# A change to a kernel

A Trainium2 kernel in raw Bass. Each change is traced through the code before it is run; then its result is given, and at the end why.

## The inputs

From the reference program:

~~~python
kernel_name = 'mk_gnn_ffn_d2_gnn_r32_83e154'
~~~

The reference program's inputs, by name, type and shape:

~~~text
x: float32 [3125, 256]
src: int32 [53125]
dst: int32 [53125]
edge_attr_32: float32 [53125, 32]
L0_gnn_Wq: float32 [256, 256]
L0_gnn_bq: float32 [256]
L0_gnn_Wk: float32 [256, 256]
L0_gnn_bk: float32 [256]
L0_gnn_Wv: float32 [256, 256]
L0_gnn_bv: float32 [256]
L0_gnn_Wo: float32 [256, 256]
L0_gnn_bo: float32 [256]
L0_ffn_Wr: float32 [256, 8]
L0_ffn_br: float32 [8]
L0_ffn_ln_g: float32 [8, 256]
L0_ffn_ln_b: float32 [8, 256]
L0_ffn_W1: float32 [8, 256, 1024]
L0_ffn_b1: float32 [8, 1024]
L0_ffn_W2: float32 [8, 1024, 256]
L0_ffn_b2: float32 [8, 256]
L1_gnn_W0: float32 [256, 256]
L1_gnn_a_src0: float32 [4, 64]
L1_gnn_a_dst0: float32 [4, 64]
L1_gnn_b0: float32 [256]
L1_gnn_W1: float32 [256, 256]
L1_gnn_a_src1: float32 [4, 64]
L1_gnn_a_dst1: float32 [4, 64]
L1_gnn_b1: float32 [256]
L1_ffn_sW1: float32 [256, 256]
L1_ffn_sb1: float32 [256]
L1_ffn_sW2: float32 [256, 128]
L1_ffn_sb2: float32 [128]
L1_ffn_sW3: float32 [128, 256]
L1_ffn_sb3: float32 [256]
L1_ffn_eW1: float32 [4, 256, 128]
L1_ffn_eb1: float32 [4, 128]
L1_ffn_eW2: float32 [4, 128, 64]
L1_ffn_eb2: float32 [4, 64]
L1_ffn_eW3: float32 [4, 64, 256]
L1_ffn_eb3: float32 [4, 256]
L1_ffn_gW: float32 [256, 4]
L1_ffn_gb: float32 [4]
~~~

## The kernel

This version passes the check below. Parts that the changes do not touch are left out, as marked.

~~~python
import concourse.bass as bass
from concourse import mybir
from contextlib import ExitStack
import numpy as np
F32, BF16, F16, I32 = mybir.dt.float32, mybir.dt.bfloat16, mybir.dt.float16, mybir.dt.int32
ALU, ACT, AX = mybir.AluOpType, mybir.ActivationFunctionType, mybir.AxisListType
P = 128
N_NODES, N_EDGES = 3125, 53125
NT = -(-N_NODES // P)
NPAD = NT * P
# ... lines 11 to 16 stand in the diff
CHAINS = 8
# ... lines 18 to 26 stand in the diff
    return (t + (1 if t >= DUMMY // P else 0)) * P
MANY_SEMS = 100
class Mem:
    past = []
# ... lines 31 to 42 left out
    def sb(self, name, shape, dt=F32):
        return self.stack.enter_context(self.nc.sbuf_tensor(f"{self.name}_{name}", shape, dt))
    def ps(self, name, shape, dt=F32):
# ... lines 46 to 92 left out
    full = EROWS - 1
# ... lines 94 to 174 left out
def build_neighbour_table(nc, c, g, x_in=None, x_rows=None):
    XC = EX * CHAINS
    with Mem(nc, f"ix{g.name}") as m:
        oh_lo = m.sb("oh_lo", [P, EU, XC, P], BF16)
        oh_hi = m.sb("oh_hi", [P, EU, XC, NT], BF16)
        zeros = m.sb("zeros", [P, WIN], BF16)
# ... lines 181 to 187 stand in the diff
                              g.lo_c[:, bass.ds(u, 1), :, :].rearrange("p a x q -> p (a x q)").unsqueeze(2).to_broadcast([P, XC, P]),
                              c.iota_b[:, :].unsqueeze(1).to_broadcast([P, XC, P]), ALU.is_equal).then_inc(done, 1)
            eng.tensor_tensor(oh_hi[:, bass.ds(u, 1), :, :].rearrange("p a t l -> p (a t) l"),
                              g.hi_c[:, bass.ds(u, 1), :, :].rearrange("p a x q -> p (a x q)").unsqueeze(2).to_broadcast([P, XC, NT]),
                              c.iota_b[:, 0:NT].unsqueeze(1).to_broadcast([P, XC, NT]), ALU.is_equal).then_inc(done, 1)
        with Mem(nc, f"ixa{g.name}") as a:
# ... lines 194 to 196 left out
            counts = a.sb("counts", [P, XC, NT])
# ... lines 198 to 200 left out
            within = a.sb("within", [P, NT])
# ... lines 202 to 206 left out
            oh_lane = a.sb("oh_lane", [P, NT, P], BF16)
            oh_tile = a.sb("oh_tile", [P, NT, NT])
# ... lines 209 to 215 stand in the diff
                                   "based", "halved", "lanes_set"))
            with nc.Block() as block:
                @block.vector
                def _(dve):
                    n = [0]
                    def step(ins):
                        n[0] += 1
                        ins.then_inc(chain, 1)
                        dve.wait_ge(chain, n[0])
# ... lines 225 to 256 left out
                    dve.tensor_reduce(sdeg[:, :], by_tile[:, :, :].rearrange("p s t -> p t s"), AX.X, ALU.max).then_inc(maxed, 1)
                    dve.tensor_tensor(oh_lane[:, :, :], rank_f[:, 0, :].unsqueeze(2).to_broadcast([P, NT, P]),
                                      c.iota_f[:, 0:P].unsqueeze(1).to_broadcast([P, NT, P]), ALU.is_equal).then_inc(valued, 1)
# ... lines 260 to 279 stand in the diff
                    step(dve.tensor_tensor(start[:, :, :], start[:, :, :], fixed[:, :, 0, :], ALU.subtract))
                @block.gpsimd
                def _(pool):
                    pool.memset(start[:, 0, :], 0.0).then_inc(started, 1)
                    pool.wait_ge(counted, 1)
# ... lines 285 to 331 left out
            snap = b.sb("snap", [P, EX, CHAINS, NT], F16)
# ... lines 333 to 456 left out
        with Mem(nc, f"ixc{g.name}") as d:
            window = d.ps("window", [P, WIN])
            RING = 8
            BATCH = 16
            oh_l = [d.sb(f"oh_l{k}", [P, P], F16) for k in range(RING)]
            oh_p = [d.sb(f"oh_p{k}", [P, P], F16) for k in range(RING)]
            oh_c = [d.sb(f"oh_c{k}", [P, WIN], F16) for k in range(RING)]
# ... lines 464 to 471 stand in the diff
                x_loaded = [d.sem(f"x_loaded{k}") for k in range(2)]
            counted, signed, tiled, tiles_out = (d.sem(x) for x in ("counted", "signed", "tiled", "tiles_out"))
            seq, made, valued, summed, stored = (d.sem(x) for x in ("seq", "made", "valued", "summed", "stored"))
            at_tile = lambda n, r: place[:, :, :, :, :].rearrange("p u x q r -> p (u x q) r")[:, bass.ds(n, 1), r:r + 1].rearrange("p a r -> p (a r)")
            values = g.val_c[:, :, :, :].rearrange("p u x q -> p (u x q)")
            max_w = MAX_WIN
# ... lines 478 to 486 stand in the diff
                        dve.tensor_copy(row_f[:, 0, :], g.order[:, :]).then_inc(row_known, 1)
                        dve.wait_ge(row_known, 1)
                        dve.tensor_scalar(row_f[:, 1, :], row_f[:, 0, :], float(DUMMY + P), -float(P), ALU.is_ge, ALU.mult).then_inc(row_known, 1)
                        dve.wait_ge(row_known, 2)
                        dve.tensor_tensor(row_f[:, 0, :], row_f[:, 0, :], row_f[:, 1, :], ALU.add).then_inc(row_known, 1)
# ... lines 492 to 494 left out
                    with dve.Fori(0, wins) as w:
                        dve.wait_ge(seq, w + 2)
                        dve.sem_inc(g.passed, 1)
                        with dve.Fori(0, ETILES // BATCH) as i:
                            for k in range(BATCH):
                                n = w * ETILES + i * BATCH + k
                                dve.wait_ge(summed, n + 1)
                                dve.tensor_scalar(oh_l[k % RING][:, :], c.iota_h[:, 0:P], at_tile(i * BATCH + k, 1), None, ALU.is_equal).then_inc(made, 1)
                                dve.tensor_scalar(oh_c[k % RING][:, :], c.iota_h[:, :], at_tile(i * BATCH + k, 0), None, ALU.is_equal).then_inc(made, 1)
                        dve.wait_ge(summed, w * ETILES + (ETILES + RING))
# ... lines 505 to 548 stand in the diff
                        with act.Fori(0, ETILES // BATCH) as i:
                            for k in range(BATCH):
                                n = w * ETILES + i * BATCH + k
                                act.wait_ge(made, n * 2 + 2)
                                act.activation(oh_p[k % RING][:, :], oh_l[k % RING][:, :], ACT.Copy,
                                               scale=values[:, bass.ds(i * BATCH + k, 1)]).then_inc(valued, 1)
# ... lines 555 to 570 left out
                def _(sp):
                    sp.sem_inc(stored, 16)
                    sp.wait_ge(g.windows_known, 1)
                    wins = sp.value_load(n_win[0:1, 0:1], min_val=1, max_val=max_w)
# ... lines 575 to 586 stand in the diff
EPS = 1e-5
def each_tile(eng, body, peel=1):
    with eng.Fori(0, (NT - peel) // 2) as i:
# ... lines 590 to 630 left out
def project(nc, c, name, weights, bias, n_out, banks, a=None, norm=None, take_dve=None, store=None, n_stores=0, load=None,
            scatter=None):
    with Mem(nc, name) as m:
        rows = m.sb("rows", [P, 2, D])
        a_t = m.sb("a_t", [P, 2, KC, P])
        turn = m.ps("turn", [P, 2, 512])
        prod = m.ps("prod", [P, 2, banks, 512])
        per = n_out // banks
        loaded = [m.sem(f"loaded{k}") for k in range(NT // GROUP)]
        tiles_in, staged, turned, copied, multiplied, taken, stored = (
            m.sem(s) for s in ("tiles_in", "staged", "turned", "copied", "mult", "taken", "stored"))
# ... lines 642 to 650 left out
        with nc.Block(no_gpsimd_drain=True) as block:
# ... lines 652 to 713 left out
            def _(dve):
                dve.sem_inc(taken, 2)
                def tile(t, s):
                    if norm is not None and not (isinstance(t, int) and t + 2 >= NT):
                        stage(dve, t + 2, s)
                    dve.wait_ge(multiplied, t + 3)
                    take_dve(dve, t, prod[:, s, :, :]).then_inc(taken, 1)
                if norm is not None:
# ... lines 722 to 728 stand in the diff
    v0 = D + h if qk else 0
    act_rounds = ROUNDS // 2 if qk else 0
    dve_rounds = ROUNDS - act_rounds
    early = GROUP if qk else NT
    groups = NT // GROUP
    with Mem(nc, name) as m:
        rows = m.sb("rows", [P, SLOTS, ROUNDS, width])
        acc = m.sb("acc", [P, NT, h, av])
# ... lines 737 to 743 stand in the diff
        part = m.ps("part", [P, SLOTS, 512])
        prod = m.sb("prod", [P, ROUNDS, D + h]) if qk else m.sb("prod", [P, ROUNDS, h])
        bias_bc = None if qk else m.sb("bias_bc", [P, D])
        idx_in = [m.sem(f"idx_in{k}") for k in range(SLOTS)]
        gathered = [m.sem(f"gathered{k}") for k in range(SLOTS)]
        (own_in, own_rest, chunk_ready, multiplied, summed, maxed, shifted, exped, weighted, act_weighted, peaked, kept, part_sum,
         rescaled, added, state_set, normed, scattered, passed, biased, gelued, bias_in, tiles_in, den) = (
            m.sem(s) for s in ("own_in", "own_rest", "chunk_ready", "multiplied", "summed", "maxed", "shifted",
                               "exped", "weighted", "act_weighted", "peaked", "kept", "part_sum", "rescaled", "added", "state_set",
# ... lines 753 to 786 stand in the diff
                def gather_own(ts, sem):
# ... lines 788 to 810 stand in the diff
                    pool.indirect_dma_start(out=out_table, out_offset=bass.IndirectOffsetOnAxis(ap=g.order[:, t:t + 1], axis=0),
                                            in_=own[:, t, 0:D], in_offset=None).then_inc(scattered, 16)
                if out_table is not None:
                    pool.wait_ge(scattered, 16 * NT)
            @block.vector
            def _(dve):
# ... lines 817 to 833 left out
                dve.wait_ge(tiles_in, 16)
                dve.sem_inc(weighted, SLOTS)
# ... lines 836 to 877 stand in the diff
                    dve.tensor_tensor(a, a, wv[:, k, ROUNDS, :, dh:dh + 1].to_broadcast([P, h, av]), ALU.mult).then_inc(rescaled, 1)
                def accumulate(k, n, t):
                    a = acc[:, bass.ds(t, 1), :, :].rearrange("p a h f -> p (a h f)")
# ... lines 881 to 911 stand in the diff
                    accumulate(SLOTS - 1 - back, last + (2 - back), t_back)
                dve.wait_ge(added, last + 3)
                dve.tensor_scalar(recip[:, 0, :, :], acc[:, :, :, dh], 1.0e-30, None, ALU.max).then_inc(den, 1)
# ... lines 915 to 919 left out
                for k in range(groups):
                    part_t = slice(GROUP * k, GROUP * (k + 1))
                    dve.tensor_tensor(own[:, part_t, 0:D].rearrange("p t (h d) -> p t h d", d=dh), acc[:, part_t, :, 0:dh],
                                      recip[:, 1, part_t, :].unsqueeze(3).to_broadcast([P, GROUP, h, dh]), ALU.mult).then_inc(normed, 1)
                    if not qk:
                        dve.wait_ge(normed, k + 1)
                        dve.tensor_tensor(own[:, part_t, 0:D], own[:, part_t, 0:D], bias_bc[:, :].unsqueeze(1).to_broadcast([P, GROUP, D]),
                                          ALU.add).then_inc(biased, 1)
# ... lines 928 to 945 stand in the diff
                        out = own[:, GROUP * k:GROUP * (k + 1), 0:D]
                        act.activation(out, out, ACT.Gelu).then_inc(gelued, 1)
# ... lines 948 to 962 stand in the diff
    t = GROUP * k
    s = t + (1 if t >= DUMMY // P else 0)
    return slice(s, s + GROUP)
NE, HID = 8, 1024
# ... lines 967 to 969 left out
SLOT_COLS = 60
# ... lines 971 to 993 left out
        counts_ps, before_ps = m.ps("counts", [P, 512]), m.ps("before", [P, 512])
        cum = m.sb("cum", [P, NE, NT + 1])
# ... lines 996 to 1004 left out
        past = m.sb("past", [P, SLOT_COLS, NE])
        exp_f = m.sb("exp_f", [P, SLOT_COLS])
        chain, ready, expd, summed, made, placed = (m.sem(x) for x in ("chain", "ready", "expd", "summed", "made", "placed"))
# ... lines 1008 to 1019 left out
                def step(ins):
                    n[0] += 1
                    ins.then_inc(chain, 1)
                    dve.wait_ge(chain, n[0])
# ... lines 1024 to 1089 left out
        x_in = m.sb("x_in", [P, D])
# ... lines 1091 to 1098 left out
        def first_tile(eng, e, least=0):
# ... lines 1100 to 1206 left out
    of = lambda k: slice(GROUP * k, GROUP * (k + 1))
# ... lines 1208 to 1210 left out
        rows, a_t = m.sb("rows", [P, GROUP, D]), m.sb("a_t", [P, 2, KC, P])
# ... lines 1212 to 1214 left out
        turn, prod = m.ps("turn", [P, 2, 512]), m.ps("prod", [P, 2, 512])
        arrived = [m.sem(f"arrived{k}") for k in range(groups)]
        (w_turned, w_copied, w_mult, extended, added, counted, averaged, rooted, inverted, normed, turned, copied, multiplied, taken, stored) = (
            m.sem(s) for s in ("w_turned", "w_copied", "w_mult", "extended", "added", "counted", "averaged", "rooted", "inverted", "normed",
                               "turned", "copied", "multiplied", "taken", "stored"))
# ... lines 1220 to 1317 left out
GW = D + 2 * GH
QH = 8
QW = D + QH
KVW = QW + D
E2, SH2, EH1, EH2 = 4, 128, 128, 64
def finish(nc, c, x, own, gw, gb, w, out, out_row):
    groups, TURNS = NT // GROUP, ((0, 1), (2, 3), (4,))
    UP, DOWN = KC + E2, 1 + E2 // 2
    of = lambda k: slice(GROUP * k, GROUP * (k + 1))
    with Mem(nc, "f") as m:
# ... lines 1328 to 1336 left out
        rows = m.sb("rows", [P, GROUP, D])
        x_t = m.sb("x_t", [P, 2, GROUP, KC, P])
        raw, gates = m.sb("raw", [P, GROUP, E2]), m.sb("gates", [P, GROUP, 8])
        peak, total = m.sb("peak", [P, GROUP]), m.sb("total", [P, GROUP])
# ... lines 1341 to 1355 left out
            m.sem(s) for s in ("loads", "built", "summed", "counted", "averaged", "rooted", "inverted", "normed", "turned", "copied", "gated", "taken",
                               "chain", "shifted", "exped", "parted", "shared", "weights",
                               "w_turned", "w_copied", "up1", "act1", "up2", "weighed", "act2", "scaled", "down", "added", "written"))
        with nc.Block(no_gpsimd_drain=True) as block:
# ... lines 1360 to 1517 left out
            def _(dve):
                n = [0]
                def step(ins):
                    n[0] += 1
                    ins.then_inc(chain, 1)
                    dve.wait_ge(chain, n[0])
# ... lines 1524 to 1591 left out
                for t in range(NT):
# ... lines 1593 to 1600 left out
                    ahead, later = k + 1 < groups, k + 2 < groups
# ... lines 1602 to 1619 left out
def program(nc, a, out):
    Mem.past.clear()
    dram = lambda name, shape, dt=F32: nc.dram_tensor(name, shape, dt, kind="Internal").ap()
# ... lines 1623 to 1631 stand in the diff
        graphs = []
# ... lines 1633 to 1642 stand in the diff
        q_rows, kv_rows, att_rows = dram("q_rows", (TABLE_ROWS, QW)), dram("kv_rows", (TABLE_ROWS, KVW)), dram("attended_rows", (TABLE_ROWS, D))
        h_rows = [dram(f"h_rows{i}", (TABLE_ROWS, GW)) for i in range(2)]
        y_rows = dram("y_rows", (MAX_SLOT_TILES + 1, P, D))
        x_rows = dram("x_rows", (P, NT, D))
        by_half = lambda v: v.rearrange("(k p) n -> p k n", p=P)
        one_row = lambda v: v.rearrange("(o n) -> o n", o=1)
        with Mem(nc, "edges") as e:
# ... lines 1650 to 1653 left out
            with Mem(nc, "qkv") as q:
                x_all = q.sb("x_all", [P, NT, D])
                qkv_w, qkv_b = q.sb("w", [P, KC, 3 * D]), q.sb("bias", [P, 3 * D])
                x_loaded, w_ready = [q.sem(f"x_loaded{k}") for k in range(NT // GROUP)], q.sem("w_ready")
# ... lines 1658 to 1678 left out
            weights_in = first.sem("weights_in")
# ... lines 1680 to 1689 left out
                own = p.sb("own", [P, NT, QW])
# ... lines 1691 to 1713 left out
    of = lambda k: slice(GROUP * k, GROUP * (k + 1))
# ... lines 1715 to 1720 left out
        rows, a_t = m.sb("rows", [P, 2 * GROUP, D]), m.sb("a_t", [P, 2, KC, P])
        turn, prod = m.ps("turn", [P, 2, 512]), m.ps("prod", [P, 2, 2, 512])
# ... lines 1723 to 1727 left out
        (cleared, lowered, filled, counted, averaged, rooted, inverted, normed, turned, copied, multiplied, taken, stored) = (
            m.sem(s) for s in ("cleared", "lowered", "filled", "counted", "averaged", "rooted", "inverted", "normed", "turned", "copied",
                               "multiplied", "taken", "stored"))
# ... lines 1731 to 1846 left out
    of = lambda k: slice(GROUP * k, GROUP * (k + 1))
# ... lines 1848 to 1856 left out
        prod = m.ps("prod", [P, GROUP, 512])
        scores = m.ps("scores", [P, 512])
        loaded = [m.sem(f"loaded{k}") for k in range(groups)]
        row_known, biased, turned, copied, used, added, scored, stored = (
            m.sem(s) for s in ("row_known", "biased", "turned", "copied", "used", "added", "scored", "stored"))
        counted, averaged, rooted, inverted, normed = ([m.sem(f"{s}{i}") for i in range(2)] for s in ("counted", "averaged", "rooted", "inverted", "normed"))
# ... lines 1863 to 2008 left out
    for name, full in ARRAYS.items():
# ... lines 2010 to 2020 left out
~~~

## The check

Each version is built for the chip and then run in the instruction-level simulator with its race detector on. The run must end, and the outputs must be finite and agree with the reference within bounds. A version can fail by a data race, a semaphore race, a deadlock, NaN or inf, wrong values, a read of memory that it has not written, or a refusal by the build. The simulator fills memory that was never written with NaN and refuses most reads of bytes that still belong to an earlier tile.

## Change 1, to the kernel above

~~~diff
--- before.py
+++ after.py
@@ -11,6 +11,7 @@
 DUMMY = 15 * P
 TABLE_ROWS = NPAD + P
 ROUNDS = 4
+TAIL_ROUNDS = ROUNDS // 2
 ROWE = 512
 EROWS = -(-N_EDGES // ROWE)
 EX = ROWE // P
@@ -18,9 +19,14 @@
 EU = EROWS // CHAINS
 ETILES = EROWS * EX
 WIN = 512
-MAX_CHUNKS = (N_EDGES + 3 * NT + 4 * NT) // ROUNDS + 1
-MAX_WIN = -(-MAX_CHUNKS * ROUNDS // WIN)
-MAX_CHUNKS = MAX_WIN * WIN // ROUNDS
+SLOTS = 4
+TAIL = 32
+SPARE = ROUNDS * (SLOTS - 1)
+MAX_WIN = -(-(N_EDGES + 3 * NT + SPARE) // WIN)
+MAX_COLS = MAX_WIN * WIN
+MAX_CHUNKS = MAX_COLS // ROUNDS
+MIN_FULL = (N_EDGES // P - 3 * NT) // ROUNDS
+MAX_FULL = MAX_CHUNKS - TAIL - SLOTS
 KEY_PAD = 4095
 RMAX = bass.bass_isa.ReduceOp.max
 def table_row(t):
@@ -181,7 +187,8 @@
         place = m.sb("place", [P, EU, EX, CHAINS, 2])
         start = m.sb("start", [P, XC, NT])
         fixed = m.sb("fixed", [P, XC, 2, NT], F16)
-        cum = m.sb("cum", [P, NT + 1])
+        cum = m.sb("cum", [P, 3, NT + 1])
+        rounds_f = m.sb("rounds_f", [P, 2, NT])
         ohs, cleared = m.sem("ohs"), m.sem("cleared")
         def one_hots(eng, u, done):
             eng.tensor_tensor(oh_lo[:, bass.ds(u, 1), :, :].rearrange("p a t l -> p (a t) l"),
@@ -209,7 +216,7 @@
             oh_val = a.sb("oh_val", [P, 2, NT, NT], BF16)
             by_tile = a.sb("by_tile", [P, NT, NT])
             sdeg, mdeg = a.sb("sdeg", [P, NT]), a.sb("mdeg", [P, NT])
-            ch_i, ch_f = a.sb("ch_i", [P, NT], I32), a.sb("ch_f", [P, NT])
+            rounds_i = a.sb("rounds_i", [P, 4, NT], I32)
             base_of = a.sb("base_of", [P, NT])
             chain, counted, classed, class_sums, laned, valued, sums, maxed, started, based, halved, lanes_set = (
                 a.sem(x) for x in ("chain", "counted", "classed", "class_sums", "laned", "valued", "sums", "maxed", "started",
@@ -260,20 +267,25 @@
                     dve.tensor_tensor(oh_val[:, 0, :, :], oh_tile[:, :, :], c.tile_row[:, :].unsqueeze(2).to_broadcast([P, NT, NT]), ALU.mult).then_inc(valued, 1)
                     dve.tensor_scalar(oh_val[:, 1, :, :], oh_tile[:, :, :], c.lane_f[:, 0:1], None, ALU.mult).then_inc(valued, 1)
                     dve.wait_ge(maxed, 2)
-                    step(dve.tensor_scalar(ch_f[:, :], mdeg[:, :], float(ROUNDS - 1), float(ROUNDS), ALU.add, ALU.max))
-                    step(dve.tensor_copy(ch_i[:, :], ch_f[:, :]))
-                    step(dve.tensor_single_scalar(ch_i[:, :], ch_i[:, :], 2, ALU.logical_shift_right))
-                    step(dve.tensor_copy(ch_f[:, :], ch_i[:, :]))
-                    step(dve.memset(cum[:, 0:1], 0.0))
-                    step(dve.tensor_tensor_scan(cum[:, 1:NT + 1], c.ones[:, 0:NT], ch_f[:, :], 0.0, ALU.mult, ALU.add))
-                    step(dve.tensor_copy(g.first_chunk[:, :], cum[:, :]))
+                    step(dve.tensor_scalar(rounds_i[:, 3, :], mdeg[:, :], 1.0, 2.0, ALU.add, ALU.max))
+                    step(dve.tensor_single_scalar(rounds_i[:, 0, :], rounds_i[:, 3, :], 1, ALU.logical_shift_right))
+                    step(dve.tensor_copy(within[:, :], rounds_i[:, 0, :]))
+                    step(dve.memset(cum[:, :, 0:1], 0.0))
+                    step(dve.tensor_tensor_scan(cum[:, 0, 1:NT + 1], c.ones[:, 0:NT], within[:, :], 0.0, ALU.mult, ALU.add))
                     step(dve.tensor_tensor(by_tile[:, :, :], oh_tile[:, :, :],
-                                           cum[:, 0:NT].unsqueeze(1).to_broadcast([P, NT, NT]), ALU.mult))
+                                           cum[:, 0, 0:NT].unsqueeze(1).to_broadcast([P, NT, NT]), ALU.mult))
                     step(dve.tensor_reduce(base_of[:, :], by_tile[:, :, :], AX.X, ALU.add))
-                    step(dve.tensor_scalar(base_of[:, :], base_of[:, :], float(ROUNDS), None, ALU.mult))
+                    step(dve.tensor_scalar(base_of[:, :], base_of[:, :], 2.0, None, ALU.mult))
                     dve.wait_ge(started, XC)
                     dve.tensor_tensor(start[:, :, :], start[:, :, :],
                                       base_of[:, :].unsqueeze(1).to_broadcast([P, XC, NT]), ALU.add).then_inc(based, 1)
+                    step(dve.tensor_single_scalar(rounds_i[:, 1, :], rounds_i[:, 0, :], 1, ALU.logical_shift_right))
+                    step(dve.tensor_single_scalar(rounds_i[:, 2, :], rounds_i[:, 0, :], 1, ALU.bitwise_and))
+                    step(dve.tensor_copy(rounds_f[:, :, :], rounds_i[:, 1:3, :]))
+                    for k in (1, 2):
+                        step(dve.tensor_tensor_scan(cum[:, k, 1:NT + 1], c.ones[:, 0:NT], rounds_f[:, k - 1, :], 0.0, ALU.mult, ALU.add))
+                    step(dve.tensor_copy(g.counts[:, 0:1], cum[:, 1, NT:NT + 1]))
+                    step(dve.tensor_scalar(g.counts[:, 1:2], cum[:, 2, NT:NT + 1], 1.0, None, ALU.max))
                     dve.wait_ge(sums, 1)
                     step(dve.tensor_copy(g.order[:, :], order_ps[:, :]))
                     dve.wait_ge(halved, 1)
@@ -464,8 +476,9 @@
             table_i = d.sb("table_i", [P, WIN], I32)
             n_win = d.sb("n_win", [P, 1], I32)
             CPL = MAX_CHUNKS // P
-            chunk_f, tile_f, tile_i = d.sb("chunk_f", [P, CPL]), d.sb("tile_f", [P, CPL]), d.sb("tile_i", [P, CPL], I32)
-            ahead = d.sb("ahead", [P, NT, CPL])
+            LISTED = CPL + TAIL
+            chunk_f, tile_f, tile_i = d.sb("chunk_f", [P, CPL]), d.sb("tile_f", [P, 2, LISTED]), d.sb("tile_i", [P, 2, LISTED], I32)
+            ahead = d.sb("ahead", [P, NT, 2, LISTED])
             if x_in is not None:
                 x_ordered, row_f, row_i = d.sb("x_ordered", [P, 2 * GROUP, D]), d.sb("row_f", [P, 2, NT]), d.sb("row_i", [P, NT], I32)
                 row_known, pad_cleared, x_stored = (d.sem(x) for x in ("row_known", "pad_cleared", "x_stored"))
@@ -478,9 +491,9 @@
             with nc.Block() as block:
                 @block.vector
                 def _(dve):
-                    dve.tensor_single_scalar(n_win[:, :], g.first_chunk[:, NT:NT + 1], WIN // ROUNDS - 1, ALU.add).then_inc(seq, 1)
+                    dve.tensor_scalar(n_win[:, :], cum[:, 0, NT:NT + 1], 2.0, float(SPARE + WIN - 1), ALU.mult, ALU.add).then_inc(seq, 1)
                     dve.wait_ge(seq, 1)
-                    dve.tensor_single_scalar(n_win[:, :], n_win[:, :], 7, ALU.logical_shift_right).then_inc(seq, 1)
+                    dve.tensor_single_scalar(n_win[:, :], n_win[:, :], 9, ALU.logical_shift_right).then_inc(seq, 1)
                     dve.wait_ge(seq, 2)
                     dve.sem_inc(g.windows_known, 1)
                     if x_in is not None:
@@ -505,44 +518,43 @@
                         dve.wait_ge(stored, w * 16 + 16)
                         dve.tensor_scalar(table_i[:, :], window[:, :], float(DUMMY), None, ALU.add).then_inc(g.window_ready, 1)
                         dve.tensor_scalar(place[:, :, :, :, 0], place[:, :, :, :, 0], -float(WIN), None, ALU.add).then_inc(seq, 1)
-                    dve.wait_ge(counted, 8)
-                    dve.tensor_scalar(tile_f[:, :], tile_f[:, :], 0.5, NT / 2, ALU.mult, ALU.add).then_inc(tiled, 1)
-                    dve.wait_ge(tiled, 1)
-                    dve.tensor_scalar(tile_f[:, :], tile_f[:, :], float(NT - 1), None, ALU.min).then_inc(tiled, 1)
-                    dve.wait_ge(tiled, 2)
-                    dve.tensor_copy(tile_i[:, :], tile_f[:, :]).then_inc(tiled, 1)
+                    dve.wait_ge(counted, 13)
+                    tile, col = tile_f[:, 0, :], tile_f[:, 1, :]
+                    dve.tensor_scalar(tile, tile, 0.5, NT / 2, ALU.mult, ALU.add).then_inc(tiled, 1)
+                    dve.scalar_tensor_tensor(col[:, 0:CPL], chunk_f[:, :], float(ROUNDS), col[:, 0:CPL], ALU.mult, ALU.add).then_inc(tiled, 1)
+                    dve.tensor_tensor(col[:, CPL:LISTED], col[:, CPL:LISTED], c.iota_f[:, 0:TAIL], ALU.add).then_inc(tiled, 1)
+                    dve.wait_ge(tiled, 3)
+                    dve.tensor_scalar(tile_i[:, 0, :], tile, float(NT - 1), None, ALU.min).then_inc(tiled, 1)
+                    dve.tensor_tensor(tile_i[:, 1, 0:CPL], col[:, 0:CPL], cum[:, 2, NT:NT + 1].to_broadcast([P, CPL]), ALU.add).then_inc(tiled, 1)
+                    dve.tensor_tensor(col[:, CPL:LISTED], col[:, CPL:LISTED], cum[:, 1, NT:NT + 1].to_broadcast([P, TAIL]), ALU.add).then_inc(tiled, 1)
+                    dve.wait_ge(tiled, 6)
+                    dve.tensor_scalar(tile_i[:, 1, CPL:LISTED], col[:, CPL:LISTED], 2.0, None, ALU.mult).then_inc(tiled, 1)
                 @block.gpsimd
                 def _(pool):
+                    def past(out, at, of):
+                        n = out.shape[-1]
+                        pool.tensor_tensor(out, at.unsqueeze(1).to_broadcast([P, NT, n]), of.unsqueeze(2).to_broadcast([P, NT, n]), ALU.subtract).then_inc(counted, 1)
+                    def counting(row, of):
+                        n = row.shape[-1]
+                        pool.tensor_tensor(row, row, of.unsqueeze(2).to_broadcast([P, NT, n]), ALU.mult).then_inc(counted, 1)
                     pool.iota(chunk_f[:, :], pattern=[[1, CPL]], base=0, channel_multiplier=CPL,
                               allow_small_or_imprecise_dtypes=True).then_inc(counted, 1)
                     pool.wait_ge(counted, 1)
-                    pool.tensor_tensor(ahead[:, :, :], chunk_f[:, :].unsqueeze(1).to_broadcast([P, NT, CPL]),
-                                       cum[:, 1:NT + 1].unsqueeze(2).to_broadcast([P, NT, CPL]), ALU.subtract).then_inc(counted, 1)
+                    for r in range(2):
+                        past(ahead[:, :, r, 0:CPL], chunk_f[:, :], cum[:, 1, 1:NT + 1])
+                        past(ahead[:, :, r, CPL:LISTED], c.iota_f[:, 0:TAIL], cum[:, 2, 1 - r:NT + 1 - r])
                     pool.wait_ge(signed, 1)
+                    counting(ahead[:, :, 1, 0:CPL], rounds_f[:, 1, :])
+                    counting(ahead[:, :, 1, CPL:LISTED], rounds_f[:, 0, :])
+                    pool.wait_ge(counted, 7)
                     for k, (n, other) in enumerate(((12, 12), (6, 6), (3, 3), (1, 1), (1, 2))):
-                        pool.tensor_tensor(ahead[:, 0:n, :], ahead[:, 0:n, :], ahead[:, other:other + n, :], ALU.add).then_inc(counted, 1)
-                        pool.wait_ge(counted, k + 3)
-                    pool.tensor_tensor(tile_f[:, :], ahead[:, 0, :], ahead[:, NT - 1, :], ALU.add).then_inc(counted, 1)
-                    if x_in is not None:
-                        pool.wait_ge(row_known, 4)
-                        for k in range(NT // GROUP):
-                            first = GROUP * (k % 2)
-                            if k >= 2:
-                                pool.wait_ge(x_stored, 16 * (k - 1))
-                            if k == NT // GROUP - 1:
-                                pool.memset(x_ordered[:, first + GROUP - 1, :], 0.0).then_inc(pad_cleared, 1)
-                                pool.wait_ge(pad_cleared, 1)
-                            for t in range(GROUP * k, GROUP * (k + 1)):
-                                n = P if t < NT - 1 else N_NODES - (NT - 1) * P
-                                pool.indirect_dma_start(out=x_ordered[0:n, first + t % GROUP, :], out_offset=None, in_=x_in,
-                                                        in_offset=bass.IndirectOffsetOnAxis(ap=row_i[0:n, t:t + 1], axis=0)).then_inc(x_loaded[k % 2], 16)
-                            pool.wait_ge(x_loaded[k % 2], 16 * GROUP * (k // 2 + 1))
-                            pool.dma_start(x_rows[:, GROUP * k:GROUP * (k + 1), :], x_ordered[:, first:first + GROUP, :]).then_inc(x_stored, 16)
-                        pool.wait_ge(x_stored, 16 * (NT // GROUP))
+                        pool.tensor_tensor(ahead[:, 0:n, :, :], ahead[:, 0:n, :, :], ahead[:, other:other + n, :, :], ALU.add).then_inc(counted, 1)
+                        pool.wait_ge(counted, k + 8)
+                    pool.tensor_tensor(tile_f[:, :, :], ahead[:, 0, :, :], ahead[:, NT - 1, :, :], ALU.add).then_inc(counted, 1)
                 @block.scalar
                 def _(act):
-                    act.wait_ge(counted, 2)
-                    act.activation(ahead[:, :, :], ahead[:, :, :], ACT.Sign, bias=c.ones[:, 0:1], scale=2.0).then_inc(signed, 1)
+                    act.wait_ge(counted, 5)
+                    act.activation(ahead[:, :, :, :], ahead[:, :, :, :], ACT.Sign, bias=c.ones[:, 0:1], scale=2.0).then_inc(signed, 1)
                     act.wait_ge(g.windows_known, 1)
                     wins = act.value_load(n_win[0:1, 0:1], min_val=1, max_val=max_w)
                     with act.Fori(0, wins) as w:
@@ -575,12 +587,15 @@
                     with sp.Fori(0, wins) as w:
                         sp.wait_ge(g.window_ready, w + 2)
                         sp.sem_inc(g.passed, 1)
-                        sp.dma_start(g.neighbours[bass.ds(w, 1), :, :].rearrange("a p c -> (a p) c"), table_i[:, :]).then_inc(stored, 16)
-                    sp.wait_ge(tiled, 3)
-                    sp.dma_start(g.tile_of.rearrange("(p n) -> p n", p=P), tile_i[:, :]).then_inc(tiles_out, 16)
+                        sp.dma_start(g.neighbours[:, bass.ds(w * WIN, WIN)], table_i[:, :]).then_inc(stored, 16)
+                    sp.wait_ge(tiled, 7)
+                    sp.dma_start(g.tile_of.rearrange("r (p n) -> p r n", p=P), tile_i[:, :, 0:CPL]).then_inc(tiles_out, 16)
+                    full = sp.value_load(g.counts[0:1, 0:1], min_val=MIN_FULL, max_val=MAX_FULL)
+                    sp.wait_ge(tiles_out, 16)
+                    sp.dma_start(g.tile_of[:, bass.ds((full + (SLOTS - 1)) // SLOTS * SLOTS, TAIL)].unsqueeze(0), tile_i[0:1, :, CPL:LISTED]).then_inc(tiles_out, 16)
                     sp.wait_ge(stored, 16 * wins + 16)
                     sp.sem_inc(g.passed, 1)
-                    sp.wait_ge(tiles_out, 16)
+                    sp.wait_ge(tiles_out, 32)
 D = 256
 KC = D // P
 GROUP = 5
@@ -722,7 +737,6 @@
                     for t in range(2):
                         stage(dve, t, t)
                 each_tile(dve, tile, peel=3)
-SLOTS = 4
 def attend(nc, c, g, name, heads, own, own_table, table, width, out_table, qk, bias_row=None, begin=None):
     h, dh = heads, D // heads
     av = dh + 1
@@ -737,7 +751,7 @@
         peak = m.sb("peak", [P, NT, h])
         new_peak = m.sb("new_peak", [P, SLOTS, 1, h])
         idx = m.sb("idx", [P, SLOTS, ROUNDS], I32)
-        tile_of = m.sb("tile_of", [1, MAX_CHUNKS], I32)
+        tile_of = m.sb("tile_of", [2, MAX_CHUNKS], I32)
         score = m.sb("score", [P, SLOTS, ROUNDS + 1, h])
         wv = m.sb("wv", [P, SLOTS, ROUNDS + 1, h, av])
         recip = m.sb("recip", [P, 2, NT, h])
@@ -753,34 +767,36 @@
                                "normed", "scattered", "passed", "biased", "gelued", "bias_in", "tiles_in", "den"))
         vectors_cleared = m.sem("vectors_cleared") if begin is not None else None
         def blocks_of(eng):
-            total = eng.value_load(g.first_chunk[0:1, NT:NT + 1], min_val=NT, max_val=MAX_CHUNKS)
-            return eng.snap((total + (SLOTS - 1)) // SLOTS)
+            full = eng.value_load(g.counts[0:1, 0:1], min_val=MIN_FULL, max_val=MAX_FULL)
+            tails = eng.value_load(g.counts[0:1, 1:2], min_val=1, max_val=NT)
+            full = eng.snap((full + (SLOTS - 1)) // SLOTS)
+            return full, eng.snap(full + (tails + (SLOTS - 1)) // SLOTS)
         with nc.Block(no_gpsimd_drain=True) as block:
             @block.sync
             def _(sp):
-                def load_idx(j, k):
-                    sp.dma_start(idx[:, k, :], g.neighbours[bass.ds(j // (WIN // ROUNDS), 1), :, bass.ds((j % (WIN // ROUNDS)) * ROUNDS, ROUNDS)]
-                                 .rearrange("a p c -> (a p) c")).then_inc(idx_in[k], 16)
+                def load_idx(col, k):
+                    sp.dma_start(idx[:, k, :], g.neighbours[:, bass.ds(col, ROUNDS)]).then_inc(idx_in[k], 16)
+                def col_of(j):
+                    return sp.value_load(tile_of[1:2, bass.ds(j, 1)], min_val=0, max_val=MAX_COLS - ROUNDS)
                 for k in range(SLOTS):
-                    load_idx(k, k)
-                sp.dma_start(tile_of[:, :], g.tile_of.rearrange("(a n) -> a n", a=1)).then_inc(tiles_in, 16)
+                    load_idx(k * ROUNDS, k)
+                sp.dma_start(tile_of[:, :], g.tile_of).then_inc(tiles_in, 16)
                 if not qk:
                     sp.dma_start(bias_bc[:, :], bias_row.rearrange("(a n) -> a n", a=1).to_broadcast([P, D])).then_inc(bias_in, 16)
-                if begin is not None:
-                    loads, late, cleared_first, weights_in = begin
-                    for dst, src in loads:
-                        sp.dma_start(dst, src).then_inc(weights_in, 16)
-                    sp.wait_ge(vectors_cleared, len(cleared_first))
-                    for dst, src in late:
-                        sp.dma_start(dst, src).then_inc(weights_in, 16)
-                blocks = blocks_of(sp)
-                with sp.Fori(1, blocks) as i:
+                full, blocks = blocks_of(sp)
+                sp.wait_ge(tiles_in, 16)
+                with sp.Fori(1, full) as i:
                     for k in range(SLOTS):
                         sp.wait_ge(gathered[k], i * (16 * ROUNDS))
                         sp.sem_inc(chunk_ready, 1)
-                        load_idx(i * SLOTS + k, k)
+                        load_idx(col_of(i * SLOTS + k), k)
+                with sp.Fori(full, blocks) as i:
+                    for k in range(SLOTS):
+                        sp.wait_ge(gathered[k], (i + full) * (16 * TAIL_ROUNDS))
+                        sp.sem_inc(chunk_ready, 1)
+                        load_idx(col_of(i * SLOTS + k), k)
                 for k in range(SLOTS):
-                    sp.wait_ge(gathered[k], blocks * (16 * ROUNDS))
+                    sp.wait_ge(gathered[k], (blocks + full) * (16 * TAIL_ROUNDS))
                     sp.sem_inc(chunk_ready, 1)
             @block.gpsimd
             def _(pool):
@@ -788,23 +804,26 @@
                     for t in ts:
                         pool.indirect_dma_start(out=own[:, t, :], out_offset=None, in_=own_table,
                                                 in_offset=bass.IndirectOffsetOnAxis(ap=g.order[:, t:t + 1], axis=0)).then_inc(sem, 16)
-                def gather_block(i):
+                def gather_block(i, rounds):
                     for k in range(SLOTS):
                         pool.wait_ge(idx_in[k], i * 16 + 16)
                         pool.wait_ge(weighted, i * SLOTS + (k + 1))
                         if act_rounds:
                             pool.wait_ge(act_weighted, i * SLOTS + (k + 1))
                         pool.sem_inc(passed, 1)
-                        for r in range(ROUNDS):
-                            pool.indirect_dma_start(out=rows[:, k, r, :], out_offset=None, in_=table,
+                        for r in range(rounds):
+                            pool.indirect_dma_start(out=rows[:, k, r * ROUNDS // rounds, :], out_offset=None, in_=table,
                                                     in_offset=bass.IndirectOffsetOnAxis(ap=idx[:, k, r:r + 1], axis=0)).then_inc(gathered[k], 16)
                 if own_table is not None:
                     gather_own(range(early), own_in)
-                gather_block(0)
+                gather_block(0, ROUNDS)
                 if own_table is not None:
                     gather_own(range(early, NT), own_rest)
-                with pool.Fori(1, blocks_of(pool)) as i:
-                    gather_block(i)
+                full, blocks = blocks_of(pool)
+                with pool.Fori(1, full) as i:
+                    gather_block(i, ROUNDS)
+                with pool.Fori(full, blocks) as i:
+                    gather_block(i, TAIL_ROUNDS)
                 for t in range(NT if out_table is not None else 0):
                     if t % GROUP == 0:
                         pool.wait_ge(normed if qk else gelued, t // GROUP + 1)
@@ -836,42 +855,45 @@
                 dve.sem_inc(added, 3)
                 dve.sem_inc(rescaled, 2)
                 dve.sem_inc(kept, 1)
-                blocks = blocks_of(dve)
+                full, blocks = blocks_of(dve)
                 def tile_at(j):
                     return dve.value_load(tile_of[0:1, bass.ds(j, 1)], min_val=0, max_val=NT - 1)
-                def begin_scores(k, n, t):
-                    row = rows[:, k, :, :]
+                def begin_scores(k, n, t, rounds):
+                    at = slice(0, ROUNDS, ROUNDS // rounds)
+                    row, of_row = rows[:, k, at, :], prod[:, at, :]
                     dve.wait_ge(kept, n)
                     dve.tensor_copy(score[:, k, ROUNDS:ROUNDS + 1, :], peak[:, bass.ds(t, 1), :]).then_inc(peaked, 1)
                     dve.wait_ge(chunk_ready, n)
                     if qk:
-                        q = own[:, bass.ds(t, 1), :].to_broadcast([P, ROUNDS, D + h])
-                        dve.tensor_tensor(prod[:, :, :], row[:, :, 0:D + h], q, ALU.mult).then_inc(multiplied, 1)
+                        q = own[:, bass.ds(t, 1), :].to_broadcast([P, rounds, D + h])
+                        dve.tensor_tensor(of_row, row[:, :, 0:D + h], q, ALU.mult).then_inc(multiplied, 1)
                     else:
-                        dve.tensor_tensor(prod[:, :, :], row[:, :, D:D + h], own[:, bass.ds(t, 1), D + h:D + 2 * h].to_broadcast([P, ROUNDS, h]),
+                        dve.tensor_tensor(of_row, row[:, :, D:D + h], own[:, bass.ds(t, 1), D + h:D + 2 * h].to_broadcast([P, rounds, h]),
                                           ALU.add).then_inc(multiplied, 1)
-                def sum_scores(k, n):
-                    s = score[:, k, 0:ROUNDS, :]
+                def sum_scores(k, n, rounds):
+                    at = slice(0, ROUNDS, ROUNDS // rounds)
+                    s, of_row = score[:, k, at, :], prod[:, at, :]
                     dve.wait_ge(multiplied, n)
                     if qk:
-                        dve.tensor_reduce(s, prod[:, :, :].rearrange("p r (h d) -> p r h d", d=av), AX.X, ALU.add).then_inc(summed, 1)
+                        dve.tensor_reduce(s, of_row.rearrange("p r (h d) -> p r h d", d=av), AX.X, ALU.add).then_inc(summed, 1)
                     else:
-                        dve.scalar_tensor_tensor(s, prod[:, :, :], 0.2, prod[:, :, :], ALU.mult, ALU.max).then_inc(summed, 1)
-                def raise_peak(k, n):
-                    s = score[:, k, :, :]
+                        dve.scalar_tensor_tensor(s, of_row, 0.2, of_row, ALU.mult, ALU.max).then_inc(summed, 1)
+                def raise_peak(k, n, rounds):
+                    s = score[:, k, 0:ROUNDS + 1:ROUNDS // rounds, :]
                     dve.wait_ge(peaked, n)
                     dve.wait_ge(summed, n)
                     dve.tensor_reduce(new_peak[:, k, 0, :], s.rearrange("p r h -> p h r"), AX.X, ALU.max).then_inc(maxed, 1)
-                def shift_scores(k, n, t):
-                    s = score[:, k, :, :]
+                def shift_scores(k, n, t, rounds):
+                    s = score[:, k, 0:ROUNDS + 1:ROUNDS // rounds, :]
                     dve.wait_ge(maxed, n)
-                    dve.tensor_tensor(s, s, new_peak[:, k, :, :].to_broadcast([P, ROUNDS + 1, h]), ALU.subtract).then_inc(shifted, 1)
+                    dve.tensor_tensor(s, s, new_peak[:, k, :, :].to_broadcast([P, rounds + 1, h]), ALU.subtract).then_inc(shifted, 1)
                     dve.tensor_copy(peak[:, bass.ds(t, 1), :], new_peak[:, k, :, :]).then_inc(kept, 1)
-                def weight_chunk(k, n):
-                    row, w = rows[:, k, :, :], wv[:, k, :, :, :]
+                def weight_chunk(k, n, rounds):
+                    at = slice(0, dve_rounds, ROUNDS // rounds)
+                    row, w = rows[:, k, at, v0:v0 + D], wv[:, k, at, :, :]
                     dve.wait_ge(exped, n)
-                    dve.tensor_tensor(w[:, 0:dve_rounds, :, 0:dh], row[:, 0:dve_rounds, v0:v0 + D].rearrange("p r (h d) -> p r h d", d=dh),
-                                      w[:, 0:dve_rounds, :, dh:dh + 1].to_broadcast([P, dve_rounds, h, dh]), ALU.mult).then_inc(weighted, 1)
+                    dve.tensor_tensor(w[:, :, :, 0:dh], row.rearrange("p r (h d) -> p r h d", d=dh),
+                                      w[:, :, :, dh:dh + 1].to_broadcast([P, w.shape[1], h, dh]), ALU.mult).then_inc(weighted, 1)
                 def rescale(k, n, t):
                     a = acc[:, bass.ds(t, 1), :, :].rearrange("p a h f -> p (a h) f")
                     dve.wait_ge(added, n)
@@ -881,31 +903,33 @@
                     dve.wait_ge(rescaled, n)
                     dve.wait_ge(part_sum, n)
                     dve.tensor_tensor(a, a, part[:, k, 0:h * av], ALU.add).then_inc(added, 1)
-                def block_of(i, first):
+                def block_of(i, first, rounds):
                     n = [k + 1 if first else dve.snap(i * SLOTS + (k + 1)) for k in range(SLOTS)]
                     t = [tile_at(0 if first else i * SLOTS)]
                     for k in range(SLOTS):
                         one, two = (k - 1) % SLOTS, (k - 2) % SLOTS
-                        begin_scores(k, n[k], t[k])
+                        begin_scores(k, n[k], t[k], rounds)
                         if not (first and k < 1):
-                            weight_chunk(one, n[k] - 1)
+                            weight_chunk(one, n[k] - 1, rounds if k else ROUNDS)
                         if k < SLOTS - 1:
                             t.append(tile_at(k + 1 if first else i * SLOTS + (k + 1)))
-                        sum_scores(k, n[k])
+                        sum_scores(k, n[k], rounds)
                         if not (first and k < 2):
                             t_two = t[k - 2] if k >= 2 else tile_at(i * SLOTS + (k - 2))
                             rescale(two, n[k], t_two)
-                        raise_peak(k, n[k])
+                        raise_peak(k, n[k], rounds)
                         if not (first and k < 2):
                             accumulate(two, n[k], t_two)
-                        shift_scores(k, n[k], t[k])
-                block_of(0, True)
+                        shift_scores(k, n[k], t[k], rounds)
+                block_of(0, True, ROUNDS)
                 if early < NT:
                     dve.wait_ge(own_rest, 16 * (NT - early))
-                with dve.Fori(1, blocks) as i:
-                    block_of(i, False)
+                with dve.Fori(1, full) as i:
+                    block_of(i, False, ROUNDS)
+                with dve.Fori(full, blocks) as i:
+                    block_of(i, False, TAIL_ROUNDS)
                 last = dve.snap(blocks * SLOTS)
-                weight_chunk(SLOTS - 1, last)
+                weight_chunk(SLOTS - 1, last, TAIL_ROUNDS)
                 for back in (1, 0):
                     t_back = tile_at(last - (back + 1))
                     rescale(SLOTS - 1 - back, last + (2 - back), t_back)
@@ -928,18 +952,24 @@
             @block.scalar
             def _(act):
                 act.sem_inc(act_weighted, SLOTS)
-                with act.Fori(0, blocks_of(act)) as i:
+                def weigh_block(i, rounds):
+                    step = ROUNDS // rounds
                     for k in range(SLOTS):
                         n = act.snap(i * SLOTS + (k + 1))
                         act.wait_ge(shifted, n)
-                        act.activation(wv[:, k, :, :, dh], score[:, k, :, :], ACT.Exp).then_inc(exped, 1)
+                        act.activation(wv[:, k, 0:ROUNDS + 1:step, :, dh], score[:, k, 0:ROUNDS + 1:step, :], ACT.Exp).then_inc(exped, 1)
                         if act_rounds:
                             act.wait_ge(exped, n)
-                            for r in range(dve_rounds, ROUNDS):
+                            for r in range(dve_rounds, ROUNDS, step):
                                 for e in range(h):
                                     last = act.activation(wv[:, k, r, e, 0:dh], rows[:, k, r, v0 + e * dh:v0 + (e + 1) * dh], ACT.Copy,
                                                           scale=wv[:, k, r, e, dh:dh + 1])
                             last.then_inc(act_weighted, 1)
+                full, blocks = blocks_of(act)
+                with act.Fori(0, full) as i:
+                    weigh_block(i, ROUNDS)
+                with act.Fori(full, blocks) as i:
+                    weigh_block(i, TAIL_ROUNDS)
                 if not qk:
                     for k in range(groups):
                         act.wait_ge(biased, k + 1)
@@ -948,15 +978,20 @@
             @block.tensor
             def _(pe):
                 pe.sem_inc(part_sum, 2)
-                with pe.Fori(0, blocks_of(pe)) as i:
+                def sum_block(i, rounds):
                     for k in range(SLOTS):
                         pe.wait_ge(weighted, i * SLOTS + (k + 1 + SLOTS))
                         if act_rounds:
                             pe.wait_ge(act_weighted, i * SLOTS + (k + 1 + SLOTS))
-                        for r in range(ROUNDS):
+                        for r in range(0, ROUNDS, ROUNDS // rounds):
                             last = pe.matmul(part[:, k, 0:h * av], c.ident[:, :], wv[:, k, r, :, :].rearrange("p h f -> p (h f)"),
-                                             start=(r == 0), stop=(r == ROUNDS - 1))
+                                             start=(r == 0), stop=(r == ROUNDS - ROUNDS // rounds))
                         last.then_inc(part_sum, 1)
+                full, blocks = blocks_of(pe)
+                with pe.Fori(0, full) as i:
+                    sum_block(i, ROUNDS)
+                with pe.Fori(full, blocks) as i:
+                    sum_block(i, TAIL_ROUNDS)
 def tiles(table, w):
     return table.rearrange("(t p) w -> p t w", p=P)
 def table_tiles(k):
@@ -1623,9 +1658,9 @@
     with Mem(nc, "all") as m:
         c = Names()
         c.lane_f, c.iota_f = m.sb("lane_f", [P, 1]), m.sb("iota_f", [P, WIN])
-        c.ident, c.before, c.ones, c.zeros = (m.sb(x, [P, P]) for x in ("ident", "before", "ones", "zeros"))
-        c.order_bias, c.ones_b, c.ident_b, c.iota_b, c.before_b = (
-            m.sb(x, [P, P], BF16) for x in ("order_bias", "ones_b", "ident_b", "iota_b", "before_b"))
+        c.ident, c.before, c.ones = (m.sb(x, [P, P]) for x in ("ident", "before", "ones"))
+        c.order_bias, c.ones_b, c.ident_b, c.iota_b, c.before_b, c.zeros = (
+            m.sb(x, [P, P], BF16) for x in ("order_bias", "ones_b", "ident_b", "iota_b", "before_b", "zeros"))
         c.ones_h = m.sb("ones_h", [P, P], F16)
         c.iota_h = m.sb("iota_h", [P, WIN], F16)
         c.minus1, c.eps = m.sb("minus1", [P, 1]), m.sb("eps", [P, 1])
@@ -1633,10 +1668,10 @@
         for name in ("s", "d"):
             g = Names()
             g.name = name
-            g.order, g.first_chunk = m.sb(f"order_{name}", [P, NT], I32), m.sb(f"first_chunk_{name}", [P, NT + 1], I32)
+            g.order, g.counts = m.sb(f"order_{name}", [P, NT], I32), m.sb(f"counts_{name}", [P, 2], I32)
             g.key_parts = dram(f"key_parts_{name}", (3, EROWS * ROWE), BF16)
-            g.tile_of = dram(f"tile_of_{name}", (MAX_CHUNKS,), I32)
-            g.neighbours = dram(f"neighbours_{name}", (MAX_WIN, P, WIN), I32)
+            g.tile_of = dram(f"tile_of_{name}", (2, MAX_CHUNKS), I32)
+            g.neighbours = dram(f"neighbours_{name}", (P, MAX_COLS), I32)
             g.hist_done, g.windows_known, g.window_ready, g.passed = (
                 m.sem(f"{x}_{name}") for x in ("hist_done", "windows_known", "window_ready", "passed"))
             graphs.append(g)
~~~

### Trace

**Step 1. Hunks in order.**
- Constants: `TAIL_ROUNDS`, `SLOTS`, `TAIL`, `SPARE`, `MAX_COLS`, `MIN_FULL` and `MAX_FULL` are added. `MAX_WIN` and `MAX_CHUNKS` are recomputed.
- Neighbour table: `cum` becomes [P,3,26]. `rounds_f` and `rounds_i` are new, and `g.counts` replaces `g.first_chunk`.
- Third scope: `tile_f`, `tile_i` and `ahead` grow. `n_win` is computed differently and `counted`/`tiled` are renumbered. The pool's `if x_in is not None:` block is deleted.
- Sync: the layout of `g.neighbours` changes, there are two stores to `g.tile_of`, and the final wait is 32.
- `attend`: `tile_of` is [2, MAX_CHUNKS]. Every engine gets a full loop and a tail loop. The sync block `if begin is not None:` is deleted.
- Program: `c.zeros` becomes BF16, and the `counts`, `tile_of` and `neighbours` tensors change.

**Step 2. Constants.** `MAX_WIN` = ceil((53125+75+12)/512) = 104. `MAX_COLS` = 53248, `MAX_CHUNKS` = 13312, CPL = 104 and LISTED = 136. `MAX_FULL` = 13276, which is already a multiple of 4, and 13276+32 = 13308 fits in 13312. `MIN_FULL` = (415-75)//4 = 85. The dynamic tail store is in bounds.

**Step 3. Space.** `ahead` is 25·2·136·4 = 27200 bytes.
- The outer scope holds oh_lo 106496, oh_hi 20800, zeros 1024, place 3328, start 3200, fixed 3200, cum 312 and rounds_f 200, which is 138560.
- The `ixc` scope holds rings 12288, table_i 2048, lists 2592, ahead 27200 and x buffers 10540, about 54.7 KB.
- The printed constants add about 6.7 KB, giving about 200000 bytes against about 212,800. The Trainium skill's SBUF page gives about 208 KiB usable. The buffers of `edges` are left out, so the total cannot be closed. Nothing printed exceeds the limit.

**Step 4. Does `counted` add up?** The iota makes 1 and four `past` calls make 5. ScalarE waits 5, then Sign increments `signed`. Two `counting` calls make 7, and the pool waits 7. The five tree adds give 8 to 12, each waited by `k + 8`, and the final add gives 13. VectorE waits 13. The two in-place `counting` calls touch disjoint ranges. The numbers agree.

**Step 5. `tiled`.** Three operations write tile, col[0:CPL] and col[CPL:], then `wait_ge(tiled, 3)`. Three more read them, then `wait_ge(tiled, 6)`. The seventh writes the tail columns. Sync waits 7. The second DMA overlaps the first one's DRAM bytes, but `sp.wait_ge(tiles_out, 16)` stands between them. Reaching 32 then needs both.

**Step 6. Are the columns right?** A full chunk j gets 4j + Σ sign·odd + Σ odd = 4j + 2·(odd tiles before), the correct column start. Tail j uses the exclusive `cum[:, 2, 0:NT]` for row 1, so its own tile's full rounds are included. (j + 2·Σfull)... the sign sum plus `cum[:, 1, NT]` gives 2·Σfull + j, then times 2 gives 4·Σfull + 2j. That is where the final pair of the odd tile starts. Padding chunks after `full` start at 4F + 2T and reach at most 12 columns further, which is SPARE. The window count (2·total + 12 + 511) >> 9 covers them.

**Step 7. Gather semaphores.** With F full blocks, slot k gets 64F by the end of them, then 32 per tail block. At tail trip i the requirement is 64F + 32(i-F) = 32(i+F), as in `(i + full) * (16 * TAIL_ROUNDS)`. After the loop it is 32(blocks+full), which matches. Each index load adds 16 per slot per block, so `idx_in[k] >= i*16+16` holds across both loops.

**Step 8. Loop seam.** At tail k = 0, `weight_chunk(one, ..., ROUNDS)` treats the previous slot 3 as full. On the first tail block this is exact. On later ones it also multiplies the stale row 1, which nothing consumes: PE sums only rows 0 and 2, and the tail gather writes only rows 0 and 2. The bytes were written by full gathers because F ≥ 22, so they are finite. Step slices 0, 2, 4 over ROUNDS+1 include the rescale entry.

**Step 9. PSUM.** Tail matmuls use `start=(r == 0)` and `stop=(r == 2)` into the same slot bank. The first one still starts the group, so the accumulation is closed correctly. `part_sum` is still one per chunk.

**Step 10. Deleted pool block.** It held `wait_ge(row_known, 4)`, the `x_ordered` memset, the `indirect_dma_start` reads of `x_in`, `pool.dma_start(x_rows[...], x_ordered[...])` and the final wait on `x_stored`. Is there another writer of `x_rows`? The printed function now writes it nowhere. VectorE still computes `row_f`, and `x_ordered`, `pad_cleared` and `x_stored` are still allocated, so the function keeps the x path without its action. `program` still creates `x_rows = dram("x_rows", (P, NT, D))` as Internal, so it has no initial contents. The `qkv` scope holds `x_all` of the same shape [P, NT, D], loaded on `x_loaded`. The loading lines are left out, so which load reads `x_rows` is not shown. If a load of `x_rows` remains, it now reads bytes never written.

**Step 11. Deleted sync block in `attend`.** It issued `loads` and `late`, each `.then_inc(weights_in, 16)`. The parameter `begin` and `vectors_cleared` remain, and `first.sem("weights_in")` is still created in `program`. No printed line now increments it. A later consumer waiting on `weights_in` would hang, or would read unloaded weights. This lies at the first `attend`, after the `qkv` projection, so it is likely met later than step 10.

**Step 12. Other places.** `c.zeros` in BF16 and any remaining use of `first_chunk` depend on left-out lines. `tile_of[1:2, ...]` is read by sync after `wait_ge(tiles_in, 16)`.

**Step 13. Weighing.** The tail-round arithmetic holds. Two removed producers remain unreplaced: the store to `x_rows` and the weight loads on `weights_in`. The first is met earlier, on every schedule, as a load of never-written DRAM holding NaN. The missing weight loads would be the next failure, as a hang. The forecast is a read of unwritten memory, with NaN or a deadlock as the nearest alternatives.

Verdict before the run: it reads memory that it has not written, or goes out of bounds (chance of passing: 6 in 100).

### Result

The version deadlocked.

~~~text
DeadlockException: Deadlock detected!
simulate(): machine quiescent with 12 timeline(s) still parked — deadlock:
  The program has branches, so an instruction said to be still to come may never run.
  Core 0: PE is stuck at I-9404 (EventSemaphore, just before kernel.py:1916): first_weights_in (Sem115) is 0 and must be >= 400. Nothing found on this core adds to it under that name.
  Core 0: DVE is stuck at I-9929 (TensorTensor, kernel.py:1978): first_weights_in (Sem115) is 0 and must be >= 400. Nothing found on this core adds to it under that name.
  Core 0: SP is stuck at I-9314 (DMACopy, kernel.py:1903): an_normed1 (Sem166) is 0 and must be >= 5. DVE I-10005 (TensorScalarPtr, kernel.py:2004) would add 1, but comes 53 instructions after I-9929, where DVE is stuck; 24 more instructions would add to it.
  Core 0: PL is st
~~~

## Trying a fix

Step 11 found this fault: the deleted `if begin is not None:` block is the producer that PE and DVE lack at `first_weights_in` (Sem115), 0 against 400. Both producers need restoring: these loads and step 10's `x_rows` store, the same slip. SP waits behind the stuck DVE; PL's line is cut.

~~~diff
--- before.py
+++ after.py
@@ -552,4 +552,20 @@
                         pool.wait_ge(counted, k + 8)
                     pool.tensor_tensor(tile_f[:, :, :], ahead[:, 0, :, :], ahead[:, NT - 1, :, :], ALU.add).then_inc(counted, 1)
+                    if x_in is not None:
+                        pool.wait_ge(row_known, 4)
+                        for k in range(NT // GROUP):
+                            first = GROUP * (k % 2)
+                            if k >= 2:
+                                pool.wait_ge(x_stored, 16 * (k - 1))
+                            if k == NT // GROUP - 1:
+                                pool.memset(x_ordered[:, first + GROUP - 1, :], 0.0).then_inc(pad_cleared, 1)
+                                pool.wait_ge(pad_cleared, 1)
+                            for t in range(GROUP * k, GROUP * (k + 1)):
+                                n = P if t < NT - 1 else N_NODES - (NT - 1) * P
+                                pool.indirect_dma_start(out=x_ordered[0:n, first + t % GROUP, :], out_offset=None, in_=x_in,
+                                                        in_offset=bass.IndirectOffsetOnAxis(ap=row_i[0:n, t:t + 1], axis=0)).then_inc(x_loaded[k % 2], 16)
+                            pool.wait_ge(x_loaded[k % 2], 16 * GROUP * (k // 2 + 1))
+                            pool.dma_start(x_rows[:, GROUP * k:GROUP * (k + 1), :], x_ordered[:, first:first + GROUP, :]).then_inc(x_stored, 16)
+                        pool.wait_ge(x_stored, 16 * (NT // GROUP))
                 @block.scalar
                 def _(act):
@@ -784,4 +800,11 @@
                 if not qk:
                     sp.dma_start(bias_bc[:, :], bias_row.rearrange("(a n) -> a n", a=1).to_broadcast([P, D])).then_inc(bias_in, 16)
+                if begin is not None:
+                    loads, late, cleared_first, weights_in = begin
+                    for dst, src in loads:
+                        sp.dma_start(dst, src).then_inc(weights_in, 16)
+                    sp.wait_ge(vectors_cleared, len(cleared_first))
+                    for dst, src in late:
+                        sp.dma_start(dst, src).then_inc(weights_in, 16)
                 full, blocks = blocks_of(sp)
                 sp.wait_ge(tiles_in, 16)
~~~

The weight loads again supply `weights_in`, and the pool again fills `x_rows` before its scope ends. Both blocks return in their old order, with their own semaphores and the buffers still allocated, so they add no space and leave `counted` and `tiled` unchanged. The remaining risk is a fault that the deadlock hid, in the tail lists, the stepped slices or a left-out use of `c.zeros`. The traced arithmetic holds, which makes a pass likely. Chance of passing: 85 in 100.

The patched version passed the check.

The run confirms that the restored loads release the waits on `weights_in` and that the version passes; it was not run on a chip. The patch cures the fault, and the tail rounds and column lists stay. It gives up only the two deletions. No run tested the `x_rows` hunk alone; its need rests on left-out loads and is likely but not proven. The printed lines show no other place to mend.

## Why change 1 failed

The rule that decides the case comes from the code and the message: a `wait_ge` whose increments no instruction makes can never pass. Before the change, the sync loops over `loads` and `late` protected the consumers. The threshold stands for 25 completions of 16, so all 25 transfers are missing, and restoring the loops brings back the data as well as the counts.

On a chip (not run) the same wait would hang, because the increments are absent from the program itself. The Trainium skill's page on debugging hangs lists unsatisfiable semaphore waits as a usual cause.

The trace in hindsight. Step 13 ranked the wrong failure first. Step 10's observation that `x_rows` loses its only printed writer is true. Step 13 then made of it a certain unwritten read "on every schedule", without establishing that the checker reports such a DRAM read and with the loading lines left out. The run stopped on `weights_in` with no report of that read; why there was none is not shown.

Step 11 had the fault that the run met. The deleted `.then_inc(weights_in, 16)` lines left no printed increment, while the NaN rested on the checker's treatment of an Internal DRAM tensor. Its alternative, that a consumer "would read unloaded weights", does not hold for the reported waits: they block first.

Step 8 holds in its conclusion but names too few stale rows. At k = 0 every tail block calls `weight_chunk` with `ROUNDS`, which covers rows 0 to `dve_rounds - 1`. With `qk` that adds, after the first tail block, the stale row 1, as the step says; without `qk`, `dve_rounds` is 4, so it adds rows 1 and 3. PE sums neither in a tail block.

To carry over. When a rewrite deletes instructions that increment semaphores, list each such semaphore and compare the increments that remain with the count of every wait that remains on it. Where the count can no longer be reached, rank the hang of that waiter above a data fault whose load is not shown to remain.
